# GroupNorm, then a forward and backward column scan with PReLU, plus residual

A Trainium2 kernel in raw Bass, and a series of changes to it. Each change is traced through the code, then its result is given.

The kernel loads `x` into `xin` by DMA, gathers channel statistics on VectorE and ScalarE, and averages them over 16-channel groups with small TensorE matmuls. GPSIMD computes `rstd` and normalises the first columns of tiles 0 to 2 into `state`; VectorE normalises the rest, partly between the first scan steps. Each of the 94 scan steps multiplies one column by the 512x512 weights in 16 matmuls, into PSUM banks 0-3 on even steps and 4-7 on odd ones. ScalarE turns each of the four output tiles into `above` (the ReLU of the biased value) and `below` (the ReLU of its negative), and VectorE adds `above` and minus slope times `below` to the state tile already in place. The semaphores `tile_done`, `above_done`, `below_done`, `part_done` and `state_ready` count tiles and order the engines.

## The reference

~~~python
import numpy as np
import jax
import jax.numpy as jnp
def _softmax(x, axis=-1):
    return jax.nn.softmax(x, axis=axis)
def _gelu(x):
    return jax.nn.gelu(x, approximate=True)
def _silu(x):
    return jax.nn.silu(x)
def _sigmoid(x):
    return jax.nn.sigmoid(x)
def _layernorm(x, axis=-1, eps=1e-05):
    m = jnp.mean(x, axis=axis, keepdims=True)
    v = jnp.var(x, axis=axis, keepdims=True)
    return (x - m) / jnp.sqrt(v + eps)
def _scatter_add(tgt, idx, src, axis=0):
    return tgt.at[idx].add(src)
def _segment_sum(src, seg, n):
    return jax.ops.segment_sum(src, seg, n)
kernel_name = 'mk_conv_preact_d1_conv_nchw2048_r4_e35d4c'
def setup_inputs(seed: int=0):
    np.random.seed(seed)
    _w = jnp.asarray
    def _rec_inputs():
        import jax
        import jax.numpy as jnp
        _gk = jax.random.key(seed)
        x = -0.0004039 + 1 * jax.random.normal(jax.random.fold_in(_gk, 1), (4, 512, 32, 48), jnp.float32)
        return x
    x = _rec_inputs()
    def _L0_conv_setup():
        import jax, jax.numpy as jnp
        import numpy as np
        key = jax.random.key(seed)
        k1, k2, k3 = jax.random.split(key, 3)
        N, C, H, W = (4, 512, 32, 48)
        feature = jax.random.normal(k1, (N, C, H, W), dtype=jnp.float32)
        conv_w = jax.random.normal(k2, (C, C, 1, 9), dtype=jnp.float32) * 0.01
        conv_b = jax.random.normal(k3, (C,), dtype=jnp.float32) * 0.01
        prelu_a = jnp.asarray(0.25, dtype=jnp.float32)
        return {'feature': feature, 'conv_w': conv_w, 'conv_b': conv_b, 'prelu_a': prelu_a}
    _L0_conv_all = _L0_conv_setup()
    _L0_conv_in = {k: v for k, v in _L0_conv_all.items() if k in ('conv_w', 'conv_b', 'prelu_a')}
    del _L0_conv_all
    return {'x': x, 'L0_conv_conv_w': _L0_conv_in['conv_w'], 'L0_conv_conv_b': _L0_conv_in['conv_b'], 'L0_conv_prelu_a': _L0_conv_in['prelu_a']}
def reference(x, L0_conv_conv_w, L0_conv_conv_b, L0_conv_prelu_a):
    import jax
    import jax.numpy as jnp
    def _L0_conv_ref(feature, conv_w, conv_b, prelu_a):
        import jax, jax.numpy as jnp
        import numpy as np
        Wc = conv_w[:, :, 0, 4]
        def step(prev, x_i):
            y = jnp.einsum('oc,nch->noh', Wc, prev) + conv_b[None, :, None]
            y = jnp.where(y >= 0, y, prelu_a * y)
            cur = y + x_i
            return (cur, cur)
        x = jnp.moveaxis(feature, 3, 0)
        _, fwd_rest = jax.lax.scan(step, x[0], x[1:])
        fl = jnp.concatenate([x[0:1], fwd_rest], axis=0)
        _, bwd_rest = jax.lax.scan(step, fl[-1], fl[:-1], reverse=True)
        out = jnp.concatenate([bwd_rest, fl[-1:]], axis=0)
        return jnp.moveaxis(out, 0, 3)
    def _gn(v, G=32, eps=1e-05):
        B_, C_, H_, W_ = v.shape
        g = v.reshape(B_, G, C_ // G, H_, W_)
        m = jnp.mean(g, axis=(2, 3, 4), keepdims=True)
        s = jnp.var(g, axis=(2, 3, 4), keepdims=True)
        return ((g - m) / jnp.sqrt(s + eps)).reshape(v.shape)
    def _ln_c(v, eps=1e-06):
        m = jnp.mean(v, axis=1, keepdims=True)
        s = jnp.var(v, axis=1, keepdims=True)
        return (v - m) / jnp.sqrt(s + eps)
    def _ln_t(v, eps=1e-05):
        m = jnp.mean(v, axis=-1, keepdims=True)
        s = jnp.var(v, axis=-1, keepdims=True)
        return (v - m) / jnp.sqrt(s + eps)
    def _to_tokens(v):
        B_, C_, H_, W_ = v.shape
        return v.reshape(B_, C_, H_ * W_).transpose(0, 2, 1)
    def _from_tokens(t, like):
        B_, C_, H_, W_ = like.shape
        return t.transpose(0, 2, 1).reshape(B_, C_, H_, W_)
    x = x + _L0_conv_ref(_gn(x), L0_conv_conv_w, L0_conv_conv_b, L0_conv_prelu_a)
    return x
_drawn_inputs = setup_inputs
def setup_inputs(seed=0):
    import zlib
    import numpy as np
    out = dict(_drawn_inputs(seed))
    spreads = {}
    factors = {'L0_conv_conv_b': 8.0}
    for name, (base, spread) in spreads.items():
        noise = np.random.default_rng([zlib.crc32(name.encode()), seed]).standard_normal(out[name].shape)
        drawn = base * np.exp(spread * noise) if base else spread * noise
        out[name] = jnp.asarray(drawn.astype(out[name].dtype))
    for name, factor in factors.items():
        out[name] = (out[name] * factor).astype(out[name].dtype)
    return out
~~~

## The kernel

This version passes the check below.

~~~python
from contextlib import ExitStack
import concourse.bass as bass
from concourse import mybir
ALU = mybir.AluOpType
ACT = mybir.ActivationFunctionType
F32 = mybir.dt.float32
P = 128
GROUP = 16
EPS = 1e-5
UNITS = [(0, 0), (0, 1), (0, 2), (0, 3), (1, 0), (1, 1), (1, 2), (2, 0), (3, 0),
         (2, 1), (3, 1), (2, 2), (3, 2), (1, 3), (2, 3), (3, 3)]
LAST_UNITS = [(0, 0), (0, 1), (0, 2), (0, 3), (1, 0), (1, 1), (2, 0), (3, 0), (2, 1), (3, 1),
              (1, 2), (2, 2), (3, 2), (1, 3), (2, 3), (3, 3)]
FIRST = [[(0, 0)], [(0, 1)],
         [(0, 2), (0, 3), (1, 0), (1, 1), (1, 2), (2, 0), (2, 1), (3, 0), (3, 1), (2, 2), (3, 2),
          (1, 3), (2, 3), (3, 3)]]
ORDER = [("part", 0), ("whole", 0), ("part", 1), ("part", 2), ("whole", 1), ("whole", 2), ("part", 3), ("whole", 3)]
PAIRS = {2: 3, 4: 5, 6: 7, 8: 9}
PIECES = {13: [16, 32], 14: [16, 16, 16], 15: [16, 16, 16]}
BY_ACT = {**{b: (0, 32) for b in range(0, 12, 2)}, 1: (0, 16), 12: (0, 16), 14: (0, 16), 15: (0, 16)}
LAST_ORDER = [(what, o) for o in range(4) for what in ("part", "whole")]
BATCHES = [(0, 0, 4), (1, 0, 4), (2, 0, 4), (3, 0, 3), (3, 3, 4)]
KEEP_UP = {(9, 0): 3, (10, 0): 3, (12, 0): 2, (13, 1): 3, (14, 1): 3, (15, 1): 1}
SPREAD = [16, 16, 16, 32, 16]
EARLY = 8
CHUNK = 4
APART = 3
OWN = 3
LATER = 10
AHEAD = 1
PER_STEP = [3, 3, 4, 3, 4, 3, 3]
def transfers(blocks, per_tile, steps):
    found = []
    for b in (b for b in range(blocks) if b not in PAIRS.values()):
        n0, n1, w0 = b % per_tile, (PAIRS[b] if b in PAIRS else b) % per_tile + 1, 0
        for i, size in enumerate(PIECES.get(b, [steps])):
            found.append((b, i, b // per_tile, n0, n1, w0, w0 + size))
            w0 += size
    return found
def scan_program(nc, x, w, par, out):
    W, _, KT, COLS = out.shape
    N = 4
    H = COLS // N
    FEAT = KT * COLS
    C = KT * P
    FWD = W - 1
    STEPS = 2 * FWD
    NBLK = KT * N
    BLK = W * H
    UNIT = 16
    FULL = UNIT * H
    LAST = len(BATCHES) - 1
    assert KT == 4 and N == 4 and W == 48 and FEAT == FULL
    with ExitStack() as ctx:
        def sb(name, shape):
            return ctx.enter_context(nc.sbuf_tensor(name, shape, F32))
        def sem(name):
            return ctx.enter_context(nc.semaphore(name))
        xin = sb("xin", [P, KT, N, W, H])
        state = sb("state", [P, W, KT, COLS])
        w_t = sb("w_t", [P, KT, C])
        above = sb("above", [P, 2, KT, COLS])
        below = sb("below", [P, 2, KT, COLS])
        same_group = sb("same_group", [P, P])
        params = sb("params", [P, KT + 1])
        centre = sb("centre", [P, P])
        negative = sb("negative", [P, KT + 1])
        minus_half = sb("minus_half", [P, N])
        eps = sb("eps", [P, 1])
        bstat = sb("bstat", [P, NBLK, 10, 3])
        chan = sb("chan", [P, KT, N, 2])
        dev2 = sb("dev2", [P, KT, N])
        minus_shift = sb("minus_shift", [P, 1])
        off2 = sb("off2", [P, 1])
        zero_eps = sb("zero_eps", [P, 2])
        goff2 = sb("goff2", [P, 1])
        var_eps = sb("var_eps", [P, KT, N])
        mean = sb("mean", [P, KT, N])
        rstd = sb("rstd", [P, KT, N])
        psum = ctx.enter_context(nc.psum_tensor("psum", [P, 8, FULL], F32))
        idle = psum[:, 3, 0:P]
        def spread(t, bank, at):
            k, n0, n1 = BATCHES[t]
            size = (n1 - n0) * SPREAD[t]
            return psum[:, bank, at:at + 2 * size].rearrange("p (v n r) -> p v n r", v=2, n=n1 - n0)
        def gsums(t):
            return spread(t, 7 if t == LAST else 6, 0)
        def gmean(t):
            return gsums(t)[:, 0]
        def gvar(t):
            return gsums(t)[:, 1]
        def gdev(t):
            return spread(t, 4, P)[:, 0]
        gshift = spread(LAST, 5, 0)[:, 0]
        goffs2 = spread(LAST, 5, 0)[:, 1]
        def pieces(b):
            return PIECES.get(b, [W])
        x_loaded = [[sem(f"x_loaded{b}_{i}") for i in range(len(pieces(b)))] for b in range(NBLK)]
        w_loaded = [sem(f"w_loaded{k}") for k in range(KT)]
        for first, second in PAIRS.items():
            x_loaded[second] = x_loaded[first]
        params_loaded = sem("params_loaded")
        negated = sem("negated")
        counts_step = sem("counts_step")
        counts_set = sem("counts_set")
        group_step = sem("group_step")
        group_made = sem("group_made")
        act_step = sem("act_step")
        act_stats = sem("act_stats")
        stats_done = sem("stats_done")
        chan_done = sem("chan_done")
        dev_done = sem("dev_done")
        centre_step = sem("centre_step")
        centre_made = sem("centre_made")
        dev2_done = sem("dev2_done")
        gshift_done = sem("gshift_done")
        shift_kept = sem("shift_kept")
        gmean_done = sem("gmean_done")
        off2_done = sem("off2_done")
        goff2_done = sem("goff2_done")
        gvar_done = sem("gvar_done")
        var_done = sem("var_done")
        last_var_done = sem("last_var_done")
        mean_kept = sem("mean_kept")
        rstd_done = sem("rstd_done")
        centred = sem("centred")
        early_done = sem("early_done")
        own_centred = sem("own_centred")
        first_done = sem("first_done")
        norm_done = sem("norm_done")
        tile_done = sem("tile_done")
        above_done = sem("above_done")
        below_done = sem("below_done")
        part_done = sem("part_done")
        state_ready = sem("state_ready")
        out_ready = sem("out_ready")
        input_added = sem("input_added")
        early_stored = sem("early_stored")
        stored = sem("stored")
        SROW, XROW = W * FEAT, NBLK * BLK
        def reg(eng, value, low, high):
            return value if isinstance(value, int) else eng.snap(value, min_val=low, max_val=high)
        def ready(eng, ap):
            eng.lower_ap(ap)
            return ap
        def state_tile(eng, step, o):
            return bass.AP(state, reg(eng, step * FEAT + o * COLS, 0, SROW - COLS), [[SROW, P], [1, COLS]])
        def state_step(eng, step):
            return bass.AP(state, reg(eng, step * FEAT, 0, SROW - FEAT), [[SROW, P], [H, NBLK], [1, H]])
        def xin_step(eng, step):
            return bass.AP(xin, reg(eng, step * H, 0, BLK - H), [[XROW, P], [BLK, NBLK], [1, H]])
        def source(j, forward):
            return j if forward else j * -1 + STEPS
        def target(j, forward):
            return j + 1 if forward else j * -1 + (STEPS - 1)
        def loop(eng, first, last, body):
            n = (last - first) // 2
            if n > 1:
                with eng.Fori(0, n) as turn:
                    for u in range(2):
                        body(turn * 2 + (first + u), (first + u) % 2)
                first += 2 * n
            for j in range(first, last):
                body(j, j % 2)
        def units(b):
            found = []
            begin = 0
            mine = BY_ACT.get(b, (0, 0))
            for i, size in enumerate(pieces(b)):
                w0 = begin
                begin += size
                while w0 < begin:
                    by_act = w0 == mine[0] and mine[1] > 0
                    w1 = mine[1] if by_act else w0 + UNIT
                    assert w1 <= begin
                    found.append((w0, w1, i, by_act))
                    w0 = w1
            return found
        def record(b, i):
            return sum(1 if by_act else 2 for _, _, _, by_act in units(b)[:i])
        def x_part(b, w0, w1):
            return xin[:, b // N, b % N, w0:w1, :].rearrange("p w h -> p (w h)")
        act_blocks = sorted(BY_ACT)
        free = {step: state[:, W - step, :, :] for step in range(1, APART + 1)}
        block = ctx.enter_context(nc.Block())
        @block.sync
        def _(sp):
            begin = 0
            for b, i, k, n0, n1, w0, w1 in transfers(NBLK, N, W):
                end = begin + P * (n1 - n0) * (w1 - w0) * H
                sp.dma_start(xin[:, k, n0:n1, w0:w1, :],
                             x[begin:end].rearrange("(p n w h) -> p n w h", p=P, n=n1 - n0, w=w1 - w0)).then_inc(
                                 x_loaded[b][i], 16)
                begin = end
            for k in range(KT):
                sp.dma_start(w_t[:, k, :], w[k * P:(k + 1) * P, :]).then_inc(w_loaded[k], 16)
            sp.dma_start(params[:, :], par[:, :]).then_inc(params_loaded, 16)
            for i in range(FWD):
                step = W - 1 - i
                sp.wait_ge(out_ready, i + 1)
                sp.dma_start(out[step], free[step] if step in free else state[:, step, :, :]).then_inc(
                    early_stored if i < APART else stored, 16)
            sp.wait_ge(state_ready, 4 * (STEPS - 1) + KT - 1)
            sp.dma_start(out[0, :, 0:KT - 1, :], state[:, 0, 0:KT - 1, :]).then_inc(stored, 16)
            sp.wait_ge(state_ready, 4 * STEPS)
            sp.dma_start(out[0, :, KT - 1, :], state[:, 0, KT - 1, :]).then_inc(stored, 16)
            sp.wait_ge(stored, 16 * (FWD - APART + 2))
        @block.tensor
        def _(pe):
            def spread_over(t, values):
                k, n0, n1 = BATCHES[t]
                return values[:, k, n0:n1].unsqueeze(2).to_broadcast([P, n1 - n0, SPREAD[t]])
            def means_and_variances(t):
                k, n0, n1 = BATCHES[t]
                both = chan[:, k, n0:n1, :].rearrange("p n v -> p v n").unsqueeze(3)
                return both.to_broadcast([P, 2, n1 - n0, SPREAD[t]])
            def group_deviations(t):
                pe.wait_ge(chan_done, t + 1)
                nc.tensor.matmul(gdev(t), centre[:, :], spread_over(t, chan[:, :, :, 0]),
                                 start=True, stop=True).then_inc(dev_done, 1)
            def group_sums(t):
                k, n0, n1 = BATCHES[t]
                if 0 < t < LAST:
                    pe.wait_ge(var_done, t)
                return nc.tensor.matmul(gsums(t), same_group[:, :], means_and_variances(t), start=t < LAST, stop=t == LAST)
            def group_variances(t):
                pe.wait_ge(dev2_done, t + 1)
                nc.tensor.matmul(gvar(t), same_group[:, :], spread_over(t, dev2),
                                 start=False, stop=True).then_inc(gvar_done, 1)
            def last_shift():
                pe.wait_ge(act_step, len(act_blocks))
                first = bstat[:, NBLK - 1, 0, 1:2]
                nc.tensor.matmul(gshift, same_group[:, :], first.unsqueeze(2).to_broadcast([P, 1, SPREAD[LAST]]),
                                 start=True, stop=True).then_inc(gshift_done, 1)
            def last_begin():
                pe.wait_ge(counts_set, 6)
                begin = zero_eps[:, :].unsqueeze(2).unsqueeze(3).to_broadcast([P, 2, 1, SPREAD[LAST]])
                nc.tensor.matmul(gsums(LAST), same_group[:, :], begin, start=True, stop=False)
            def last_means():
                pe.wait_ge(chan_done, LAST + 1)
                group_sums(LAST).then_inc(gmean_done, 1)
            def last_offsets():
                pe.wait_ge(off2_done, 1)
                nc.tensor.matmul(goffs2, same_group[:, :], off2[:, :].unsqueeze(2).to_broadcast([P, 1, SPREAD[LAST]]),
                                 start=True, stop=True).then_inc(gvar_done, 1)
            def keep_up(b, i):
                pe.wait_ge(x_loaded[b][i], 16)
                with pe.Fori(0, KEEP_UP[b, i]):
                    for _ in range(2):
                        nc.tensor.matmul(idle, same_group[:, :], same_group[:, :], start=True, stop=True)
            def first_units(units):
                for k, o in units:
                    if o == 0:
                        pe.wait_ge(w_loaded[k], 16)
                        if k < KT - 1:
                            pe.wait_ge(early_done, k * (EARLY // CHUNK) + 1)
                        else:
                            pe.wait_ge(first_done, 1)
                    mm = nc.tensor.matmul(psum[:, o, 0:COLS], w_t[:, k, o * P:(o + 1) * P], state[:, 0, k, :],
                                          start=k == 0, stop=k == KT - 1)
                    if k == KT - 1:
                        mm.then_inc(tile_done, 1)
            pe.wait_ge(group_made, 1)
            pe.wait_ge(centre_made, 1)
            group_deviations(0)
            group_sums(0)
            group_variances(0)
            group_deviations(1)
            group_sums(1)
            keep_up(9, 0)
            group_variances(1)
            keep_up(10, 0)
            keep_up(12, 0)
            group_deviations(2)
            group_sums(2)
            group_variances(2)
            keep_up(13, 1)
            keep_up(14, 1)
            group_deviations(3)
            group_sums(3)
            last_shift()
            last_begin()
            group_variances(3)
            keep_up(15, 1)
            first_units(FIRST[0])
            last_means()
            first_units(FIRST[1])
            last_offsets()
            first_units(FIRST[2])
            def slot(forward, units=UNITS):
                def body(j, par):
                    xs = [ready(pe, state_tile(pe, source(j, forward), k)) for k in range(KT)]
                    before = [reg(pe, j * 4 + (k - 3), 1, 4 * STEPS) for k in range(KT)]
                    seen = set()
                    for k, o in units:
                        if k not in seen:
                            seen.add(k)
                            pe.wait_ge(state_ready, before[k])
                        mm = nc.tensor.matmul(psum[:, 4 * par + o, 0:COLS], w_t[:, k, o * P:(o + 1) * P],
                                              xs[k], start=k == 0, stop=k == 3)
                        if k == 3:
                            mm.then_inc(tile_done, 1)
                return body
            loop(pe, 1, FWD, slot(True))
            loop(pe, FWD, STEPS - 1, slot(False))
            slot(False, LAST_UNITS)(STEPS - 1, (STEPS - 1) % 2)
        @block.scalar
        def _(act):
            act.wait_ge(counts_set, 6)
            junk = state[:, W - 2:W, :, :].rearrange("p w k c -> p (w k c)")
            def act_unit(nth):
                b = act_blocks[nth]
                i, (w0, w1, piece, _) = next((i, u) for i, u in enumerate(units(b)) if u[3])
                return bstat[:, b, record(b, i), :], x_part(b, w0, w1), (w1 - w0) * H, x_loaded[b][piece]
            def unit_mean(nth):
                rec, part, size, loaded = act_unit(nth)
                act.wait_ge(loaded, 16)
                nc.scalar.activation(junk[:, 0:size], part, ACT.Identity, scale=1.0 / size,
                                     accum_out=rec[:, 1:2]).then_inc(act_step, 1)
            def unit_squares(nth):
                rec, part, size, _ = act_unit(nth)
                act.wait_ge(act_step, nth + 1)
                nc.scalar.activation(junk[:, 0:size], part, ACT.Square, scale=-1.0, bias=rec[:, 1:2],
                                     accum_out=rec[:, 2:3]).then_inc(act_stats, 1)
                act.wait_ge(act_stats, nth + 1)
            def unit_stats(nth):
                unit_mean(nth)
                unit_squares(nth)
            def square_deviations(t):
                k, n0, n1 = BATCHES[t]
                act.wait_ge(dev_done, t + 1)
                nc.scalar.activation(dev2[:, k, n0:n1], gdev(t)[:, :, 0], ACT.Square).then_inc(dev2_done, 1)
            def keep_mean(t):
                k, n0, n1 = BATCHES[t]
                nc.scalar.activation(mean[:, k, n0:n1], gmean(t)[:, :, 0], ACT.Identity).then_inc(mean_kept, 1)
            def group_values(t):
                k, n0, n1 = BATCHES[t]
                act.wait_ge(gvar_done, t + 1)
                nc.scalar.activation(var_eps[:, k, n0:n1], gvar(t)[:, :, 0], ACT.Identity,
                                     bias=eps[:, 0:1]).then_inc(var_done, 1)
                keep_mean(t)
            unit_stats(0)
            unit_stats(1)
            unit_stats(2)
            unit_stats(3)
            square_deviations(0)
            group_values(0)
            unit_stats(4)
            unit_stats(5)
            square_deviations(1)
            unit_mean(6)
            group_values(1)
            unit_squares(6)
            unit_stats(7)
            square_deviations(2)
            group_values(2)
            unit_stats(8)
            unit_mean(9)
            square_deviations(3)
            unit_squares(9)
            group_values(3)
            act.wait_ge(gshift_done, 1)
            nc.scalar.activation(minus_shift[:, :], gshift[:, :, 0], ACT.Identity, scale=-1.0).then_inc(shift_kept, 1)
            act.wait_ge(shift_kept, 1)
            act.wait_ge(chan_done, LAST + 1)
            nc.scalar.activation(off2[:, :], chan[:, KT - 1, N - 1:N, 0], ACT.Square,
                                 bias=minus_shift[:, :]).then_inc(off2_done, 1)
            act.wait_ge(gmean_done, 1)
            keep_mean(LAST)
            nc.scalar.activation(goff2[:, :], gmean(LAST)[:, :, 0], ACT.Square,
                                 bias=minus_shift[:, :]).then_inc(goff2_done, 1)
            act.wait_ge(params_loaded, 16)
            nc.scalar.mul(negative[:, :], params[:, :], -1.0).then_inc(negated, 1)
            act.wait_ge(negated, 1)
            def body(j, par):
                nth = [reg(act, j * 4 + (o + 1), 1, 4 * STEPS) for o in range(KT)]
                for o in range(KT):
                    act.wait_ge(tile_done, nth[o])
                    z = psum[:, 4 * par + o, 0:COLS]
                    nc.scalar.activation(below[:, par, o, :], z, ACT.Relu, bias=negative[:, o:o + 1],
                                         scale=-1.0).then_inc(below_done, 1)
                    nc.scalar.activation(above[:, par, o, :], z, ACT.Relu, bias=params[:, o:o + 1],
                                         scale=1.0).then_inc(above_done, 1)
            loop(act, 0, STEPS, body)
        @block.vector
        def _(dve):
            def unit_stats(b, i):
                w0, w1, piece, _ = units(b)[i]
                dve.wait_ge(x_loaded[b][piece], 16)
                return nc.vector.bn_stats(bstat[:, b, record(b, i):record(b, i) + 2, :].rearrange("p r v -> p (r v)"),
                                          x_part(b, w0, w1))
            def block_stats(b):
                for i, u in enumerate(units(b)):
                    if not u[3]:
                        last = unit_stats(b, i)
                last.then_inc(stats_done, 1)
            def channel_stats(b):
                dve.wait_ge(stats_done, b + 1)
                if b in act_blocks:
                    dve.wait_ge(act_stats, act_blocks.index(b) + 1)
                used = record(b, len(units(b)))
                return nc.vector.bn_aggr(chan[:, b // N, b % N, :],
                                         bstat[:, b, 0:used, :].rearrange("p r v -> p (r v)"))
            def normalise(n, k, w0, w1):
                return nc.vector.tensor_scalar(
                    state[:, w0:w1, k, n * H:(n + 1) * H], xin[:, k, n, w0:w1, :],
                    mean[:, k, n:n + 1], rstd[:, k, n:n + 1], ALU.subtract, ALU.mult)
            dve.wait_ge(counts_set, 6)
            for b in range(NBLK - 2):
                block_stats(b)
                if b % N != 0:
                    channel_stats(b - 1)
                if b % N == N - 1:
                    channel_stats(b).then_inc(chan_done, 1)
            b = NBLK - 1
            unit_stats(b - 1, 1)
            channel_stats(b - 2)
            unit_stats(b - 1, 2).then_inc(stats_done, 1)
            channel_stats(b - 1).then_inc(chan_done, 1)
            unit_stats(b, 1)
            unit_stats(b, 2).then_inc(stats_done, 1)
            channel_stats(b).then_inc(chan_done, 1)
            k, n = KT - 1, N - 1
            dve.wait_ge(gvar_done, LAST + 1)
            dve.wait_ge(goff2_done, 1)
            nc.vector.tensor_scalar(var_eps[:, k, n:N], gvar(LAST)[:, :, 0], goff2[:, :], goffs2[:, :, 0],
                                    ALU.subtract, ALU.add).then_inc(last_var_done, 1)
            def alike(values, w0, w1):
                return values[:, k, :].unsqueeze(1).unsqueeze(3).to_broadcast([P, w1 - w0, N, H])
            def own(w0, w1):
                return state[:, w0:w1, k, :].rearrange("p w (n h) -> p w n h", n=N)
            def own_subtract(w0, w1):
                nc.vector.tensor_tensor(own(w0, w1), xin[:, k, :, w0:w1, :].rearrange("p n w h -> p w n h"),
                                        alike(mean, w0, w1), ALU.subtract).then_inc(own_centred, 1)
            def own_multiply(w0, w1):
                return nc.vector.tensor_tensor(own(w0, w1), own(w0, w1), alike(rstd, w0, w1), ALU.mult)
            dve.wait_ge(mean_kept, LAST + 1)
            own_subtract(0, 1)
            own_subtract(1, OWN)
            dve.wait_ge(own_centred, 1)
            dve.wait_ge(rstd_done, LAST + 1)
            own_multiply(0, 1).then_inc(first_done, 1)
            dve.wait_ge(own_centred, 2)
            own_multiply(1, OWN)
            def slot(forward, order=ORDER):
                def body(j, par):
                    sts = [ready(dve, state_tile(dve, target(j, forward), o)) for o in range(KT)]
                    nth = [reg(dve, j * 4 + (o + 1), 1, 4 * STEPS) for o in range(KT)]
                    def part(o):
                        dve.wait_ge(below_done, nth[o])
                        nc.vector.scalar_tensor_tensor(sts[o], below[:, par, o, :], negative[:, KT:KT + 1], sts[o],
                                                       ALU.mult, ALU.add).then_inc(part_done, 1)
                    def whole(o):
                        dve.wait_ge(part_done, nth[o])
                        dve.wait_ge(above_done, nth[o])
                        nc.vector.tensor_tensor(sts[o], above[:, par, o, :], sts[o], ALU.add).then_inc(state_ready, 1)
                    for what, o in order:
                        (part if what == "part" else whole)(o)
                return body
            later = [(n, KT - 1, OWN, EARLY) for n in range(N)]
            later += [(n, KT - 2, CHUNK, EARLY) for n in range(N)]
            OWNED = len(later)
            later += [(n, k, w0, w0 + LATER) for w0 in range(EARLY, W, LATER) for k in range(KT) for n in range(N)]
            assert (W - EARLY) % LATER == 0
            done = [AHEAD]
            for j in range(len(later)):
                if done[-1] < len(later):
                    done.append(done[-1] + (PER_STEP[j] if j < len(PER_STEP) else 2))
            beside = len(done) - 1
            def normalise_more(first, last):
                for q, (n, k, w0, w1) in enumerate(later[first:last]):
                    ins = normalise(n, k, w0, w1)
                    if first + q in (N - 1, OWNED - 1) or first + q >= OWNED and (first + q + 1 - OWNED) % NBLK == 0:
                        ins.then_inc(norm_done, 1)
            normalise_more(0, AHEAD)
            dve.wait_ge(first_done, 1)
            dve.wait_ge(early_done, (KT - 2) * (EARLY // CHUNK) + 1)
            dve.wait_ge(negated, 1)
            for j in range(beside):
                if j + 1 == OWN:
                    assert done[j] >= N, "normalised too late"
                    dve.wait_ge(norm_done, 1)
                if j + 1 == CHUNK:
                    assert done[j] >= OWNED, "normalised too late"
                    dve.wait_ge(norm_done, 2)
                if j + 1 >= EARLY and (j + 1 - EARLY) % LATER == 0:
                    chunks = 1 + (j + 1 - EARLY) // LATER
                    assert done[j] >= OWNED + chunks * NBLK, "normalised too late"
                    dve.wait_ge(norm_done, 2 + chunks)
                slot(True)(j, j % 2)
                normalise_more(done[j], done[j + 1])
            dve.wait_ge(norm_done, 2 + (len(later) - OWNED) // NBLK)
            loop(dve, beside, FWD, slot(True))
            def add_input(step):
                place = ready(dve, state_step(dve, step))
                return nc.vector.tensor_tensor(place, place, ready(dve, xin_step(dve, step)), ALU.add)
            def slot_out(j, par):
                slot(False)(j, par)
                add_input(source(j, False)).then_inc(out_ready, 1)
            def add_apart(step):
                nc.vector.tensor_tensor(free[step].rearrange("p k (n h) -> p (k n) h", n=N), state_step(dve, step),
                                        xin_step(dve, step), ALU.add).then_inc(out_ready, 1)
            add_input(0).then_inc(input_added, 1)
            dve.wait_ge(input_added, 1)
            loop(dve, FWD, STEPS - APART, slot_out)
            dve.wait_ge(early_stored, 16 * APART)
            dve.wait_ge(state_ready, 4 * (STEPS - APART))
            add_apart(APART)
            for j in range(STEPS - APART, STEPS - 1):
                slot(False)(j, j % 2)
                dve.wait_ge(state_ready, 4 * (j + 1))
                add_apart(target(j, False))
            slot(False, LAST_ORDER)(STEPS - 1, (STEPS - 1) % 2)
        @block.gpsimd
        def _(pool):
            nc.gpsimd.memset(bstat[:, :, :, :], float(FULL)).then_inc(counts_step, 1)
            pool.wait_ge(counts_step, 1)
            nc.gpsimd.memset(bstat[:, 0:12:2, 0, 0:1], float(2 * FULL)).then_inc(counts_set, 2)
            nc.gpsimd.memset(minus_half[:, :], -0.5).then_inc(counts_set, 1)
            nc.gpsimd.memset(eps[:, :], EPS).then_inc(counts_set, 1)
            nc.gpsimd.memset(zero_eps[:, 0:1], 0.0).then_inc(counts_set, 1)
            nc.gpsimd.memset(zero_eps[:, 1:2], EPS).then_inc(counts_set, 1)
            groups = same_group[:, :].rearrange("p (a b) -> p a b", b=GROUP)
            nc.gpsimd.memset(same_group[:, :], 1.0 / GROUP).then_inc(group_step, 1)
            pool.wait_ge(group_step, 1)
            nc.gpsimd.affine_select(out=groups, in_=groups, compare_op=ALU.is_ge, fill=0.0, base=0,
                                    pattern=[[-GROUP, P // GROUP], [0, GROUP]],
                                    channel_multiplier=1).then_inc(group_step, 1)
            pool.wait_ge(group_step, 2)
            nc.gpsimd.affine_select(out=groups, in_=groups, compare_op=ALU.is_ge, fill=0.0, base=GROUP - 1,
                                    pattern=[[GROUP, P // GROUP], [0, GROUP]],
                                    channel_multiplier=-1).then_inc(group_made, 1)
            pool.wait_ge(group_made, 1)
            nc.gpsimd.tensor_scalar(centre[:, :], same_group[:, :], -1.0, None, ALU.mult).then_inc(centre_step, 1)
            pool.wait_ge(centre_step, 1)
            nc.gpsimd.affine_select(out=centre[:, :], in_=centre[:, :], compare_op=ALU.not_equal,
                                    fill=1.0 - 1.0 / GROUP, base=0, pattern=[[-1, P]],
                                    channel_multiplier=1).then_inc(centre_made, 1)
            pool.wait_ge(counts_set, 6)
            def scale(t):
                k, n0, n1 = BATCHES[t]
                pool.wait_ge(*((last_var_done, 1) if t == LAST else (var_done, t + 1)))
                nc.gpsimd.tensor_tensor(rstd[:, k, n0:n1], var_eps[:, k, n0:n1], minus_half[:, n0:n1],
                                        ALU.pow).then_inc(rstd_done, 1)
            def early(values, k, w0, w1):
                return values[:, k, :].unsqueeze(1).unsqueeze(3).to_broadcast([P, w1 - w0, N, H])
            def place(k, w0, w1):
                return state[:, w0:w1, k, :].rearrange("p w (n h) -> p w n h", n=N)
            def subtract(k, w0, w1):
                nc.gpsimd.tensor_tensor(place(k, w0, w1), xin[:, k, :, w0:w1, :].rearrange("p n w h -> p w n h"),
                                        early(mean, k, w0, w1), ALU.subtract).then_inc(centred, 1)
            def multiply(k, w0, w1, nth):
                pool.wait_ge(centred, nth)
                nc.gpsimd.tensor_tensor(place(k, w0, w1), place(k, w0, w1), early(rstd, k, w0, w1),
                                        ALU.mult).then_inc(early_done, 1)
            nth = 0
            for t in range(KT - 1):
                scale(t)
                pool.wait_ge(mean_kept, t + 1)
                pool.wait_ge(rstd_done, t + 1)
                for w0 in range(0, EARLY if t < KT - 2 else CHUNK, CHUNK):
                    subtract(t, w0, w0 + CHUNK)
                    nth += 1
                    multiply(t, w0, w0 + CHUNK, nth)
            scale(LAST - 1)
            scale(LAST)
def kernel(**inputs):
    import numpy as np
    import concourse.bacc as bacc
    from concourse.bass_utils import run_bass_kernel_spmd
    x = np.asarray(inputs["x"])
    N, C, H, W = x.shape
    KT = C // P
    taps = np.asarray(inputs["L0_conv_conv_w"])
    bias = np.asarray(inputs["L0_conv_conv_b"]).reshape(KT, P).T
    slope = np.broadcast_to(np.asarray(inputs["L0_conv_prelu_a"]).reshape(1, 1), (P, 1))
    tiles = x.reshape(N, KT, P, H, W).transpose(1, 2, 0, 4, 3)
    arrays = {
        "in_x": np.concatenate([tiles[k, :, n0:n1, w0:w1, :].ravel() for _, _, k, n0, n1, w0, w1 in transfers(KT * N, N, W)]),
        "in_w": taps[:, :, 0, taps.shape[3] // 2].T,
        "in_par": np.concatenate([bias, slope], axis=1),
    }
    arrays = {name: np.ascontiguousarray(a) for name, a in arrays.items()}
    nc = bacc.Bacc("TRN2", target_bir_lowering=False, num_devices=1, dynamic_dma_scratch_size=1024)
    aps = [nc.dram_tensor(name, a.shape, mybir.dt.from_np(a.dtype), kind="ExternalInput").ap()
           for name, a in arrays.items()]
    out = nc.dram_tensor("out_y", (W, P, KT, N * H), F32, kind="ExternalOutput").ap()
    scan_program(nc, *aps, out)
    r = run_bass_kernel_spmd(nc, [arrays], core_ids=[0])
    y = r.results[0]["out_y"].reshape(W, P, KT, N, H)
    return np.ascontiguousarray(y.transpose(3, 2, 1, 4, 0).reshape(N, C, H, W))
~~~

## The check

Each version is built for the chip and then run in the instruction-level simulator with its race detector on. The run must end, and the outputs must be finite and agree with the reference within bounds. A version can fail by a data race (a PSUM bank conflict among them), a semaphore race, a deadlock, NaN or inf, wrong values, a read of memory that it has not written, or a refusal by the build. The simulator fills memory that was never written with NaN and refuses most reads of bytes that still belong to an earlier tile.

## Change 1, to the kernel above

~~~diff
--- before.py
+++ after.py
@@ -447,13 +447,13 @@
                     sts = [ready(dve, state_tile(dve, target(j, forward), o)) for o in range(KT)]
                     nth = [reg(dve, j * 4 + (o + 1), 1, 4 * STEPS) for o in range(KT)]
                     def part(o):
+                        dve.wait_ge(above_done, nth[o])
+                        nc.vector.tensor_tensor(sts[o], above[:, par, o, :], sts[o], ALU.add).then_inc(part_done, 1)
+                    def whole(o):
+                        dve.wait_ge(part_done, nth[o])
                         dve.wait_ge(below_done, nth[o])
                         nc.vector.scalar_tensor_tensor(sts[o], below[:, par, o, :], negative[:, KT:KT + 1], sts[o],
-                                                       ALU.mult, ALU.add).then_inc(part_done, 1)
-                    def whole(o):
-                        dve.wait_ge(part_done, nth[o])
-                        dve.wait_ge(above_done, nth[o])
-                        nc.vector.tensor_tensor(sts[o], above[:, par, o, :], sts[o], ALU.add).then_inc(state_ready, 1)
+                                                       ALU.mult, ALU.add).then_inc(state_ready, 1)
                     for what, o in order:
                         (part if what == "part" else whole)(o)
                 return body
~~~

This change swaps the two vector updates of a step, so that `part` now adds `above` and raises `part_done`, and `whole` then adds the scaled `below` and raises `state_ready`. Two things are to be checked: whether each update waits for the ScalarE write of the buffer it reads, and whether `above` and `below` of one `par` are both consumed before ScalarE rewrites them two steps later.

For every tile ScalarE's `body` writes `below[:, par, o, :]` and then `above[:, par, o, :]`, raising `below_done` and `above_done` by one each. Tiles go o = 0 to 3, so after tile o of step j each count is 4j + o + 1, which is `nth[o]`. The new `part` reads `above` behind `dve.wait_ge(above_done, nth[o])`, and the new `whole` reads `below` behind `dve.wait_ge(below_done, nth[o])`. Both update `sts[o]`; `whole` also waits for `part_done`, and both orders run the parts with o rising, so that count belongs to its own tile. Each read is covered.

At step j + 2 ScalarE rewrites the same `par` after a `tile_done` wait. That increment comes from a `k == 3` matmul, issued after TensorE waited for `before[3]` = 4(j + 2) on `state_ready`. Only `whole` raises `state_ready`, once per tile and after that tile's `part`. A count of 4(j + 2) therefore means that all eight updates of step j are complete, so both buffers are consumed before the rewrite.

Verdict: it passes the check.

Result: the version passed the check.

## Change 2, to the kernel above

~~~diff
--- before.py
+++ after.py
@@ -11,8 +11,8 @@
          (2, 1), (3, 1), (2, 2), (3, 2), (1, 3), (2, 3), (3, 3)]
 LAST_UNITS = [(0, 0), (0, 1), (0, 2), (0, 3), (1, 0), (1, 1), (2, 0), (3, 0), (2, 1), (3, 1),
               (1, 2), (2, 2), (3, 2), (1, 3), (2, 3), (3, 3)]
-FIRST = [[(0, 0)], [(0, 1)],
-         [(0, 2), (0, 3), (1, 0), (1, 1), (1, 2), (2, 0), (2, 1), (3, 0), (3, 1), (2, 2), (3, 2),
+FIRST = [[(0, 0), (0, 1)], [(0, 2)],
+         [(0, 3), (1, 0), (1, 1), (1, 2), (2, 0), (2, 1), (2, 2), (3, 0), (3, 1), (3, 2),
           (1, 3), (2, 3), (3, 3)]]
 ORDER = [("part", 0), ("whole", 0), ("part", 1), ("part", 2), ("whole", 1), ("whole", 2), ("part", 3), ("whole", 3)]
 PAIRS = {2: 3, 4: 5, 6: 7, 8: 9}
@@ -97,6 +97,7 @@
             return PIECES.get(b, [W])
         x_loaded = [[sem(f"x_loaded{b}_{i}") for i in range(len(pieces(b)))] for b in range(NBLK)]
         w_loaded = [sem(f"w_loaded{k}") for k in range(KT)]
+        w_more = sem("w_more")
         for first, second in PAIRS.items():
             x_loaded[second] = x_loaded[first]
         params_loaded = sem("params_loaded")
@@ -192,7 +193,9 @@
                              x[begin:end].rearrange("(p n w h) -> p n w h", p=P, n=n1 - n0, w=w1 - w0)).then_inc(
                                  x_loaded[b][i], 16)
                 begin = end
-            for k in range(KT):
+            sp.dma_start(w_t[:, 0, 0:C // 2], w[0:P, 0:C // 2]).then_inc(w_loaded[0], 16)
+            sp.dma_start(w_t[:, 0, C // 2:C], w[0:P, C // 2:C]).then_inc(w_more, 16)
+            for k in range(1, KT):
                 sp.dma_start(w_t[:, k, :], w[k * P:(k + 1) * P, :]).then_inc(w_loaded[k], 16)
             sp.dma_start(params[:, :], par[:, :]).then_inc(params_loaded, 16)
             for i in range(FWD):
@@ -256,6 +259,8 @@
                             pe.wait_ge(early_done, k * (EARLY // CHUNK) + 1)
                         else:
                             pe.wait_ge(first_done, 1)
+                    if (k, o) == (0, KT // 2):
+                        pe.wait_ge(w_more, 16)
                     mm = nc.tensor.matmul(psum[:, o, 0:COLS], w_t[:, k, o * P:(o + 1) * P], state[:, 0, k, :],
                                           start=k == 0, stop=k == KT - 1)
                     if k == KT - 1:
~~~

This change loads `w_t[:, 0, :]` in two halves, the second signalled by `w_more`, and regroups the first step's matmuls in `FIRST`. Two things are to be checked: whether every matmul that reads the second half of `w_t[:, 0, :]` is issued after the `w_more` wait, and whether the new `FIRST` issues each unit once, behind its `early_done` or `first_done` wait, with the `tile_done` increments in order.

`w_t[:, 0, :]` has 512 columns, and the second DMA writes columns 256 to 511. Unit (0, o) reads `o * P:(o + 1) * P`, so only (0, 2) and (0, 3) touch that half. The test `(k, o) == (0, KT // 2)` is (0, 2), the only unit of `FIRST[1]`; (0, 3) opens `FIRST[2]`, and the step loops follow in the same TensorE stream. The wait asks for 16, the DMA gives 16, and SP issues that DMA with no wait in front. Every reader of the second half stands behind the wait.

The lists hold 2 + 1 + 13 = 16 units, each pair once. (0, 0), (1, 0), (2, 0) and (3, 0) come first for their `k`, so the `o == 0` waits cover the rest. They ask `early_done` for 1, 3 and 5, and GPSIMD raises it 2 + 2 + 1 times. (3, 0) asks for `first_done`, which needs the fifth `gvar_done` from `last_offsets()`, issued before `FIRST[2]`. The `k == KT - 1` units run o = 0, 1, 2, 3, so `tile_done` counts tiles in order.

Verdict: it passes the check.

Result: the version passed the check.

## Change 3, on top of change 1

~~~diff
--- before.py
+++ after.py
@@ -11,11 +11,9 @@
          (2, 1), (3, 1), (2, 2), (3, 2), (1, 3), (2, 3), (3, 3)]
 LAST_UNITS = [(0, 0), (0, 1), (0, 2), (0, 3), (1, 0), (1, 1), (2, 0), (3, 0), (2, 1), (3, 1),
               (1, 2), (2, 2), (3, 2), (1, 3), (2, 3), (3, 3)]
-FIRST = [[(0, 0)], [(0, 1)],
-         [(0, 2), (0, 3), (1, 0), (1, 1), (1, 2), (2, 0), (2, 1), (3, 0), (3, 1), (2, 2), (3, 2),
-          (1, 3), (2, 3), (3, 3)]]
+FIRST = [UNITS[:1], UNITS[1:]]
 ORDER = [("part", 0), ("whole", 0), ("part", 1), ("part", 2), ("whole", 1), ("whole", 2), ("part", 3), ("whole", 3)]
-PAIRS = {2: 3, 4: 5, 6: 7, 8: 9}
+PAIRS = {0: 1, 2: 3, 4: 5, 6: 7, 8: 9}
 PIECES = {13: [16, 32], 14: [16, 16, 16], 15: [16, 16, 16]}
 BY_ACT = {**{b: (0, 32) for b in range(0, 12, 2)}, 1: (0, 16), 12: (0, 16), 14: (0, 16), 15: (0, 16)}
 LAST_ORDER = [(what, o) for o in range(4) for what in ("part", "whole")]
@@ -185,13 +183,13 @@
         block = ctx.enter_context(nc.Block())
         @block.sync
         def _(sp):
-            begin = 0
-            for b, i, k, n0, n1, w0, w1 in transfers(NBLK, N, W):
-                end = begin + P * (n1 - n0) * (w1 - w0) * H
-                sp.dma_start(xin[:, k, n0:n1, w0:w1, :],
-                             x[begin:end].rearrange("(p n w h) -> p n w h", p=P, n=n1 - n0, w=w1 - w0)).then_inc(
-                                 x_loaded[b][i], 16)
-                begin = end
+            for b in (b for b in range(NBLK) if b not in PAIRS.values()):
+                n1 = (PAIRS[b] if b in PAIRS else b) % N + 1
+                w0 = 0
+                for i, size in enumerate(pieces(b)):
+                    sp.dma_start(xin[:, b // N, b % N:n1, w0:w0 + size, :],
+                                 x[b // N, :, b % N:n1, w0:w0 + size, :]).then_inc(x_loaded[b][i], 16)
+                    w0 += size
             for k in range(KT):
                 sp.dma_start(w_t[:, k, :], w[k * P:(k + 1) * P, :]).then_inc(w_loaded[k], 16)
             sp.dma_start(params[:, :], par[:, :]).then_inc(params_loaded, 16)
@@ -204,6 +202,7 @@
             sp.dma_start(out[0, :, 0:KT - 1, :], state[:, 0, 0:KT - 1, :]).then_inc(stored, 16)
             sp.wait_ge(state_ready, 4 * STEPS)
             sp.dma_start(out[0, :, KT - 1, :], state[:, 0, KT - 1, :]).then_inc(stored, 16)
+            sp.wait_ge(early_stored, 16 * APART)
             sp.wait_ge(stored, 16 * (FWD - APART + 2))
         @block.tensor
         def _(pe):
@@ -236,10 +235,9 @@
                 pe.wait_ge(counts_set, 6)
                 begin = zero_eps[:, :].unsqueeze(2).unsqueeze(3).to_broadcast([P, 2, 1, SPREAD[LAST]])
                 nc.tensor.matmul(gsums(LAST), same_group[:, :], begin, start=True, stop=False)
-            def last_means():
+            def last_sums():
                 pe.wait_ge(chan_done, LAST + 1)
                 group_sums(LAST).then_inc(gmean_done, 1)
-            def last_offsets():
                 pe.wait_ge(off2_done, 1)
                 nc.tensor.matmul(goffs2, same_group[:, :], off2[:, :].unsqueeze(2).to_broadcast([P, 1, SPREAD[LAST]]),
                                  start=True, stop=True).then_inc(gvar_done, 1)
@@ -283,10 +281,8 @@
             group_variances(3)
             keep_up(15, 1)
             first_units(FIRST[0])
-            last_means()
+            last_sums()
             first_units(FIRST[1])
-            last_offsets()
-            first_units(FIRST[2])
             def slot(forward, units=UNITS):
                 def body(j, par):
                     xs = [ready(pe, state_tile(pe, source(j, forward), k)) for k in range(KT)]
@@ -377,10 +373,10 @@
                 for o in range(KT):
                     act.wait_ge(tile_done, nth[o])
                     z = psum[:, 4 * par + o, 0:COLS]
+                    nc.scalar.activation(above[:, par, o, :], z, ACT.Relu, bias=params[:, o:o + 1],
+                                         scale=1.0).then_inc(above_done, 1)
                     nc.scalar.activation(below[:, par, o, :], z, ACT.Relu, bias=negative[:, o:o + 1],
                                          scale=-1.0).then_inc(below_done, 1)
-                    nc.scalar.activation(above[:, par, o, :], z, ACT.Relu, bias=params[:, o:o + 1],
-                                         scale=1.0).then_inc(above_done, 1)
             loop(act, 0, STEPS, body)
         @block.vector
         def _(dve):
@@ -574,9 +570,8 @@
     taps = np.asarray(inputs["L0_conv_conv_w"])
     bias = np.asarray(inputs["L0_conv_conv_b"]).reshape(KT, P).T
     slope = np.broadcast_to(np.asarray(inputs["L0_conv_prelu_a"]).reshape(1, 1), (P, 1))
-    tiles = x.reshape(N, KT, P, H, W).transpose(1, 2, 0, 4, 3)
     arrays = {
-        "in_x": np.concatenate([tiles[k, :, n0:n1, w0:w1, :].ravel() for _, _, k, n0, n1, w0, w1 in transfers(KT * N, N, W)]),
+        "in_x": x.reshape(N, KT, P, H, W).transpose(1, 2, 0, 4, 3),
         "in_w": taps[:, :, 0, taps.shape[3] // 2].T,
         "in_par": np.concatenate([bias, slope], axis=1),
     }
~~~

This change pairs blocks 0 and 1, loads `xin` from a five-dimensional `x`, merges the last statistics matmuls into `last_sums`, swaps ScalarE's two writes and adds an `early_stored` wait. Two things are to be checked: whether every `xin` slice receives its matching `x` slice before its `x_loaded` wait passes, and whether `off2_done` can be raised without work that TensorE issues after `last_sums`.

The host array is now `x.reshape(N, KT, P, H, W).transpose(1, 2, 0, 4, 3)`, indexed tile, partition, n, w, h. The source `x[b // N, :, b % N:n1, w0:w0 + size, :]` and the destination name the same tile, n range and w range. Leaders 0, 2, 4, 6 and 8 load two blocks each, 10 to 15 load one, and each list in `PIECES` sums to 48, so all 16 blocks are filled. `x_loaded[second] = x_loaded[first]` makes block 1 wait on block 0's semaphore, whose one DMA covers n = 0 and 1 and gives the 16 asked for.

`last_sums` raises `gmean_done` and then waits for `off2_done`. ScalarE raises that after `gshift_done`, `shift_kept` and `chan_done` 5. `gshift_done` comes from `last_shift()`, and ScalarE's preceding `group_values(3)` needs `group_variances(3)`; both are issued before `FIRST[0]`. VectorE raises the fifth `chan_done` before it waits on any `gvar_done`. No input of `off2_done` comes from `UNITS[1:]`, so TensorE proceeds.

The added `early_stored` wait asks for 48, which three DMAs of 16 supply. The swap of ScalarE's writes is covered, because `part` waits for `above_done` and `whole` for `below_done`, each at `nth[o]`. `FIRST` still holds the 16 pairs of `UNITS`, with (k, 0) first for each k.

Verdict: it passes the check.

Result: the version passed the check.

## Change 4, on top of change 3

~~~diff
--- before.py
+++ after.py
@@ -27,18 +27,9 @@
 LATER = 10
 AHEAD = 1
 PER_STEP = [3, 3, 4, 3, 4, 3, 3]
-def transfers(blocks, per_tile, steps):
-    found = []
-    for b in (b for b in range(blocks) if b not in PAIRS.values()):
-        n0, n1, w0 = b % per_tile, (PAIRS[b] if b in PAIRS else b) % per_tile + 1, 0
-        for i, size in enumerate(PIECES.get(b, [steps])):
-            found.append((b, i, b // per_tile, n0, n1, w0, w0 + size))
-            w0 += size
-    return found
 def scan_program(nc, x, w, par, out):
-    W, _, KT, COLS = out.shape
-    N = 4
-    H = COLS // N
+    KT, _, N, W, H = x.shape
+    COLS = N * H
     FEAT = KT * COLS
     C = KT * P
     FWD = W - 1
@@ -443,15 +434,28 @@
                     sts = [ready(dve, state_tile(dve, target(j, forward), o)) for o in range(KT)]
                     nth = [reg(dve, j * 4 + (o + 1), 1, 4 * STEPS) for o in range(KT)]
                     def part(o):
+                        dve.wait_ge(below_done, nth[o])
+                        nc.vector.scalar_tensor_tensor(sts[o], below[:, par, o, :], negative[:, KT:KT + 1], sts[o],
+                                                       ALU.mult, ALU.add).then_inc(part_done, 1)
+                    def whole(o):
+                        dve.wait_ge(part_done, nth[o])
                         dve.wait_ge(above_done, nth[o])
-                        nc.vector.tensor_tensor(sts[o], above[:, par, o, :], sts[o], ALU.add).then_inc(part_done, 1)
-                    def whole(o):
+                        nc.vector.tensor_tensor(sts[o], above[:, par, o, :], sts[o], ALU.add).then_inc(state_ready, 1)
+                    def by_max(o):
+                        dve.wait_ge(tile_done, nth[o])
+                        dve.wait_ge(above_done, nth[o])
+                        nc.vector.scalar_tensor_tensor(sts[o], psum[:, o, 0:COLS], negative[:, o:o + 1],
+                                                       above[:, par, o, :], ALU.max, ALU.add).then_inc(part_done, 1)
+                    def by_max_part(o):
                         dve.wait_ge(part_done, nth[o])
                         dve.wait_ge(below_done, nth[o])
                         nc.vector.scalar_tensor_tensor(sts[o], below[:, par, o, :], negative[:, KT:KT + 1], sts[o],
                                                        ALU.mult, ALU.add).then_inc(state_ready, 1)
-                    for what, o in order:
-                        (part if what == "part" else whole)(o)
+                    for what, o in ORDER:
+                        if first and o == 0:
+                            (by_max if what == "part" else by_max_part)(o)
+                        else:
+                            (part if what == "part" else whole)(o)
                 return body
             later = [(n, KT - 1, OWN, EARLY) for n in range(N)]
             later += [(n, KT - 2, CHUNK, EARLY) for n in range(N)]
~~~

This change takes dimensions from `x.shape`, deletes `transfers`, restores the below-then-above update, and adds `by_max` and `by_max_part` for tile 0 when `first` is true. Two things are to be checked: whether `first`, as `body` resolves it, holds only for steps whose tile lies in `psum[:, o, 0:COLS]`, and whether the two new functions leave the normalised input plus the PReLU value in `sts[o]`.

`first` is no parameter of `slot` and is not assigned in the vector block, so `body` takes it from `scan_program`, where `for first, second in PAIRS.items():` leaves it at 8. It is true at every step, and odd steps read `psum[:, 0, 0:COLS]`, bank 0, although their tile 0 lies in bank 4. `by_max` also writes `sts[o]` without reading it, which loses the normalised input. Both are faults of value, met only when the outputs are compared; step 0 breaks earlier.

At step 0 ScalarE reads `z`, bank 0 on 128 partitions, twice. The first activation writes `above` and raises `above_done` to 1; the second then reads the same bank to write `below`. VectorE's `by_max(0)` waits for `tile_done` 1 and `above_done` 1, then reads bank 0. `tile_done` orders it after TensorE and `above_done` after ScalarE's first read only. `below_done` is first awaited in `by_max_part`, which follows. ScalarE's second read and VectorE's read are unordered in one bank. The Trainium skill's "PSUM — Partial Sum Buffer" page says that reads against reads collide too, without hardware arbitration: a data race.

Verdict: it fails with a data race.

Result: the version failed with a data race.

~~~text
PsumBankConflict: PSUM bank conflict (core 0): DVE READ(psum) and the earlier Activation READ(psum) both use PSUM bank 0, partitions 0-31, and nothing orders them: the earlier instruction is Activation instruction #39 and engine DVE is only synchronized with Activation instructions through #38. Two engines may not access one 2048-byte PSUM bank within the same 32-partition quadrant at the same time, reads included and whether or not their bytes overlap (here partitions 0-127 on Activation and 0-127 on DVE): the bank is one single-ported RAM per partition and the hardware does not arbitrate. On trn2 the NEFF runs to completion and NRT reports TRAINIUM_NC_ERROR_TYPE_PSUM_COLLISION (NRT_EXEC_COMPLETED_WITH_ERR, code 1004), a colliding read can return corrupted data and a colliding Activation or DVE write is mostly dropped; measured for every pairing of a PE write, an Activation read or write and a DVE read or write in one block, clean across quadrants and across banks. Order the two with a semaphore wait, or put them on different banks. (neuron-cc's scheduler fences such pairs, in a pass concourse does not run; Tile serializes the accesses to each PSUM bank.)
[cut]
~~~

## Change 5, on top of change 2

~~~diff
--- before.py
+++ after.py
@@ -459,8 +459,21 @@
                         dve.wait_ge(part_done, nth[o])
                         dve.wait_ge(above_done, nth[o])
                         nc.vector.tensor_tensor(sts[o], above[:, par, o, :], sts[o], ALU.add).then_inc(state_ready, 1)
-                    for what, o in order:
-                        (part if what == "part" else whole)(o)
+                    def by_max(o):
+                        dve.wait_ge(tile_done, nth[o])
+                        dve.wait_ge(above_done, nth[o])
+                        nc.vector.scalar_tensor_tensor(sts[o], psum[:, o, 0:COLS], negative[:, o:o + 1],
+                                                       above[:, par, o, :], ALU.max, ALU.add).then_inc(part_done, 1)
+                    def by_max_part(o):
+                        dve.wait_ge(part_done, nth[o])
+                        dve.wait_ge(below_done, nth[o])
+                        nc.vector.scalar_tensor_tensor(sts[o], below[:, par, o, :], negative[:, KT:KT + 1], sts[o],
+                                                       ALU.mult, ALU.add).then_inc(state_ready, 1)
+                    for what, o in ORDER:
+                        if first and o == 0:
+                            (by_max if what == "part" else by_max_part)(o)
+                        else:
+                            (part if what == "part" else whole)(o)
                 return body
             later = [(n, KT - 1, OWN, EARLY) for n in range(N)]
             later += [(n, KT - 2, CHUNK, EARLY) for n in range(N)]
@@ -492,7 +505,7 @@
                     chunks = 1 + (j + 1 - EARLY) // LATER
                     assert done[j] >= OWNED + chunks * NBLK, "normalised too late"
                     dve.wait_ge(norm_done, 2 + chunks)
-                slot(True)(j, j % 2)
+                slot(True, j == 0)(j, j % 2)
                 normalise_more(done[j], done[j + 1])
             dve.wait_ge(norm_done, 2 + (len(later) - OWNED) // NBLK)
             loop(dve, beside, FWD, slot(True))
~~~

This change adds `by_max` and `by_max_part` for tile 0 when `first` is true, iterates over `ORDER`, and passes `j == 0` as the second argument of `slot`. Two things are to be checked: whether `by_max` keeps the normalised input that `sts[o]` must contribute to the new state, and whether the `first` that `body` reads is the value passed to `slot` and is true only at the first step.

At step j, `sts[0]` holds the normalised column j + 1 going forward, or the forward state going backward, and the new state must add the PReLU value to it. `part` and `whole` pass `sts[o]` as both input and output. `by_max` passes it as output only: its inputs are `psum[:, o, 0:COLS]`, `negative[:, o:o + 1]` and `above`. With z the product and b the bias, it stores max(z, -b) + relu(z + b), which is 2 relu(z + b) - b. `by_max_part` then adds minus slope times `below`. The old contents of `sts[0]` are overwritten and enter nowhere.

`slot(True, j == 0)` binds its second argument to `order`, which the new loop over `ORDER` does not read. `first` is a free name in `body`; the nearest binding is `for first, second in PAIRS.items():` in `scan_program`, which ends at 8. The test therefore holds for tile 0 at all 94 steps, both directions. On odd steps bank 0 still holds the previous step's product, since the odd step's own tile 0 is in bank 4. Channels 0 to 127 are wrong, and the matmuls carry the error into the other tiles.

Verdict: it gives wrong values.

Result: the version gave wrong values.

~~~text
output 0 (4, 512, 32, 48): relative error 2.665e-01 (under 2e-2 is asked for); farthest at (3, 43, 4, 0): 0.1631857305765152 for -8.191437721252441
~~~

## Change 6, on top of change 3

~~~diff
--- before.py
+++ after.py
@@ -27,18 +27,9 @@
 LATER = 10
 AHEAD = 1
 PER_STEP = [3, 3, 4, 3, 4, 3, 3]
-def transfers(blocks, per_tile, steps):
-    found = []
-    for b in (b for b in range(blocks) if b not in PAIRS.values()):
-        n0, n1, w0 = b % per_tile, (PAIRS[b] if b in PAIRS else b) % per_tile + 1, 0
-        for i, size in enumerate(PIECES.get(b, [steps])):
-            found.append((b, i, b // per_tile, n0, n1, w0, w0 + size))
-            w0 += size
-    return found
 def scan_program(nc, x, w, par, out):
-    W, _, KT, COLS = out.shape
-    N = 4
-    H = COLS // N
+    KT, _, N, W, H = x.shape
+    COLS = N * H
     FEAT = KT * COLS
     C = KT * P
     FWD = W - 1
@@ -443,13 +434,13 @@
                     sts = [ready(dve, state_tile(dve, target(j, forward), o)) for o in range(KT)]
                     nth = [reg(dve, j * 4 + (o + 1), 1, 4 * STEPS) for o in range(KT)]
                     def part(o):
-                        dve.wait_ge(above_done, nth[o])
-                        nc.vector.tensor_tensor(sts[o], above[:, par, o, :], sts[o], ALU.add).then_inc(part_done, 1)
+                        dve.wait_ge(below_done, nth[o])
+                        nc.vector.scalar_tensor_tensor(sts[o], below[:, par, o, :], negative[:, KT:KT + 1], sts[o],
+                                                       ALU.mult, ALU.add).then_inc(part_done, 1)
                     def whole(o):
                         dve.wait_ge(part_done, nth[o])
-                        dve.wait_ge(below_done, nth[o])
-                        nc.vector.scalar_tensor_tensor(sts[o], below[:, par, o, :], negative[:, KT:KT + 1], sts[o],
-                                                       ALU.mult, ALU.add).then_inc(state_ready, 1)
+                        dve.wait_ge(above_done, nth[o])
+                        nc.vector.tensor_tensor(sts[o], above[:, par, o, :], sts[o], ALU.add).then_inc(state_ready, 1)
                     for what, o in order:
                         (part if what == "part" else whole)(o)
                 return body
~~~

This change deletes `transfers`, takes the dimensions from `x.shape`, and makes `part` add the scaled `below` and `whole` add `above`. Two things are to be checked: whether the waits of `part` and `whole` cover the buffers they read while ScalarE writes `above` before `below`, and whether `x.shape` supplies the same `KT`, `N`, `W`, `H` and `COLS` as before with no use of `transfers` left.

In the version it starts from, ScalarE writes `above[:, par, o, :]` first and `below[:, par, o, :]` second, each with its own semaphore; after tile o of step j both counts are 4j + o + 1, the value `nth[o]`. The new `part` reads `below` behind `below_done`, and the new `whole` reads `above` behind `above_done`, so each read names its own producer whichever is written first. `whole` also waits for `part_done` before it updates `sts[o]` again. ScalarE rewrites a `par` two steps later, behind `tile_done` from matmuls that waited for `state_ready` at 4(j + 2). Only `whole` raises that count, after its `part`, so both buffers have been read.

The host array `in_x` has shape (4, 128, 4, 48, 32), and `KT, _, N, W, H = x.shape` gives 4, 4, 48 and 32. `COLS` is 4 * 32 = 128 and `FEAT` 512, equal to `FULL`, so the assert holds. The load loop on SP works from `PAIRS` and `pieces`, and the host passes the transposed array whole, so nothing calls `transfers`.

Verdict: it passes the check.

Result: the version passed the check.
